# Feature interaction over 16 blocks: a lane-permuted layout of the bilinear buffer, and output stores of odd blocks spread over all 128 staging partitions

A Trainium2 kernel in raw Bass, reviewed for correctness before it was run.

## The reference

~~~python
import numpy as np
import jax
import jax.numpy as jnp
def _softmax(x, axis=-1):
    return jax.nn.softmax(x, axis=axis)
def _gelu(x):
    return jax.nn.gelu(x, approximate=True)
def _silu(x):
    return jax.nn.silu(x)
def _sigmoid(x):
    return jax.nn.sigmoid(x)
def _layernorm(x, axis=-1, eps=1e-05):
    m = jnp.mean(x, axis=axis, keepdims=True)
    v = jnp.var(x, axis=axis, keepdims=True)
    return (x - m) / jnp.sqrt(v + eps)
def _scatter_add(tgt, idx, src, axis=0):
    return tgt.at[idx].add(src)
def _segment_sum(src, seg, n):
    return jax.ops.segment_sum(src, seg, n)
kernel_name = 'mk_rec_standalone_d1_rec_r8_f1486a'
def setup_inputs(seed: int=0):
    np.random.seed(seed)
    _w = jnp.asarray
    def _rec_inputs():
        import jax
        import jax.numpy as jnp
        _rk = jax.random.key(seed)
        r_feature = -0.0002422 + 0.999987 * jax.random.normal(jax.random.fold_in(_rk, 1), (2048, 200, 64), jnp.float32)
        return r_feature
    r_feature = _rec_inputs()
    def _L0_rec_setup():
        import jax, jax.numpy as jnp
        import numpy as np
        B, F, E = (256, 200, 64)
        key = jax.random.key(seed)
        k1, k2 = jax.random.split(key)
        feature = jax.random.normal(k1, (B, F, E), dtype=jnp.float32)
        weight = 0.01 * jax.random.normal(k2, (F, E, E), dtype=jnp.float32)
        return {'feature': feature, 'weight': weight}
    _L0_rec_all = _L0_rec_setup()
    _L0_rec_in = {k: v for k, v in _L0_rec_all.items() if k in ('weight',)}
    del _L0_rec_all
    return {'r_feature': r_feature, 'L0_rec_weight': _L0_rec_in['weight']}
def reference(r_feature, L0_rec_weight):
    import jax
    import jax.numpy as jnp
    def _L0_rec_ref(feature, weight):
        import jax, jax.numpy as jnp
        import numpy as np
        B, F, E = (256, 200, 64)
        bilinear = jnp.einsum('bie,ied->bid', feature, weight)
        out = jnp.einsum('bid,bjd->bij', bilinear, feature)
        return out
    y = _L0_rec_ref(r_feature, L0_rec_weight)
    return y
_drawn_inputs = setup_inputs
def setup_inputs(seed=0):
    import zlib
    import numpy as np
    out = dict(_drawn_inputs(seed))
    spreads = {}
    factors = {}
    for name, (base, spread) in spreads.items():
        noise = np.random.default_rng([zlib.crc32(name.encode()), seed]).standard_normal(out[name].shape)
        drawn = base * np.exp(spread * noise) if base else spread * noise
        out[name] = jnp.asarray(drawn.astype(out[name].dtype))
    for name, factor in factors.items():
        out[name] = (out[name] * factor).astype(out[name].dtype)
    return out
~~~

## The kernel before

This version passed the check below.

~~~python
from contextlib import ExitStack
import concourse.bass as bass
from concourse import mybir
from concourse.alu_op_type import AluOpType as ALU
F32 = mybir.dt.float32
def feature_interaction(nc, feature, weight, out):
    B, F, E = feature.shape
    NB = 128
    BLOCKS = B // NB
    FH = F // 2
    C = 4
    R = 4
    LINES = FH // C
    GROUPS = [8] * (FH // 8) + [FH % 8]
    NG = len(GROUPS)
    QUADS = NB // R
    PB = 2
    SETS_B = NB // PB
    XSLOTS = 2
    TILES = 4
    OSLOTS = 10
    WSLOTS = 4
    FA = FH // 16 * 16
    APART = 4
    TOP = FA + APART * (FH - FA - 1) + 1
    BUNDLES = [range(2 * v, 2 * v + 2) for v in range(NG // 2 - 1)] + [range(NG // 2 * 2 - 2, NG)]
    NV = len(BUNDLES)
    XPAIRS = max(sum(GROUPS[u] for u in bundle) for bundle in BUNDLES)
    assert 2 * E == 128 and B % NB == 0 and FH % 8 == C and R == 2 * PB
    assert PB * F <= 512 and OSLOTS % 2 == 0 and TOP <= NB
    feature_v = feature.rearrange("b f e -> b (f e)")
    weight_v = weight.rearrange("(m h) e d -> h e m d", h=2)
    out_v = out.rearrange("b (m h) j -> m b (h j)", h=2)
    transposed_at = {3: 0, 9: 1, 19: 2, 29: 3, 40: 4, 50: 5}
    weighed_at = {9: 0, 19: 1, 29: 2, 40: 3, 50: 4, 59: 5}
    assert sorted(transposed_at.values()) == sorted(weighed_at.values()) == list(range(NV))
    assert all(s // 2 + WSLOTS - 1 >= min(2 * BUNDLES[v][-1] + 1, LINES - 1) for s, v in transposed_at.items())
    assert all(PB * (s + 1) >= (8 * BUNDLES[v][-1] + 8 if v + 1 < NV else TOP) for s, v in weighed_at.items())
    uses = []
    for u in BUNDLES[0]:
        uses.append(("transposes", u))
    for v in range(NV):
        if v + 1 < NV:
            uses += [("transposes", u) for u in BUNDLES[v + 1]]
        uses += [("bilinear", u) for u in BUNDLES[v]]
    for n in range(BLOCKS):
        for s in range(SETS_B):
            uses.append(("scores", n * SETS_B + s))
            if n + 1 < BLOCKS and s in transposed_at:
                uses += [("transposes", (n + 1) * NG + u) for u in BUNDLES[transposed_at[s]]]
            if n + 1 < BLOCKS and s in weighed_at:
                uses += [("bilinear", (n + 1) * NG + u) for u in BUNDLES[weighed_at[s]]]
    turn = {use: k for k, use in enumerate(uses)}
    ctx = ExitStack()
    with ctx:
        def sbuf(name, shape):
            return ctx.enter_context(nc.sbuf_tensor(name, shape, F32))
        def sem(name):
            return ctx.enter_context(nc.semaphore(name))
        w = sbuf("w", [128, FH, E])
        ident = sbuf("ident", [128, 128])
        x = sbuf("x", [128, XSLOTS, 2 * E * XPAIRS])
        xt = sbuf("xt", [128, QUADS, QUADS, C, R])
        bl = sbuf("bl", [128, NB, NB])
        win = sbuf("win", [128, WSLOTS, R, F + 1])
        staging = sbuf("staging", [TOP, OSLOTS, PB, 2, F])
        ps = [ctx.enter_context(nc.psum_tensor(f"ps{q}", [128, 2, 512], F32)) for q in range(TILES)]
        w_loaded = [sem(f"w_loaded{i}") for i in range(NG)]
        x_loaded = [sem(f"x_loaded{i}") for i in range(XSLOTS)]
        ident_zero = sem("ident_zero")
        ident_ready = sem("ident_ready")
        transposed = sem("transposed")
        xt_stored = sem("xt_stored")
        bilinear_done = sem("bilinear_done")
        bl_stored = sem("bl_stored")
        own_filled = sem("own_filled")
        win_filled = sem("win_filled")
        scores_done = sem("scores_done")
        staged_act = sem("staged_act")
        staged_dve = sem("staged_dve")
        out_written = [sem(f"out_written{i}") for i in range(OSLOTS)]
        rest_written = [sem(f"rest_written{i}") for i in range(OSLOTS // 2)]
        margin_zero = sem("margin_zero")
        block = ctx.enter_context(nc.Block())
        def tile_of(what, at):
            return ps[turn[what, at] % TILES]
        def transpose_tile(n, u):
            cells = tile_of("transposes", n * NG + u)[:].rearrange("p l (k c r) -> p l k c r", c=C, r=R)
            return cells[:, 0:GROUPS[u] // C]
        def bilinear_tile(n, u):
            return tile_of("bilinear", n * NG + u)
        def line_of_xt(n, t):
            return xt[:, t, :, :, :] if n % 2 == 0 else xt[:, :, t, :, :]
        def group_of_xt(n, u):
            lines = slice(2 * u, 2 * u + GROUPS[u] // C)
            if n % 2 == 0:
                return xt[:, lines].rearrange("p l k c r -> p k l (c r)")
            return xt[:, :, lines].rearrange("p k l c r -> p k l (c r)")
        def quad_of_xt(n, k):
            return xt[:, 0:LINES, k, :, :] if n % 2 == 0 else xt[:, k, 0:LINES, :, :]
        def places_of(u):
            return slice(8 * u, 8 * u + GROUPS[u]) if 8 * u < FA else slice(FA, TOP, APART)
        def group_of_bl(n, u):
            return bl[:, places_of(u), :] if n % 2 == 0 else bl[:, :, places_of(u)]
        def row_of_bl(n, b):
            return bl[:, b, 0:TOP] if n % 2 else bl[:, 0:TOP, b]
        def staged_by_dve(s):
            return s % 3 == 2
        def wait_staged(engine, s):
            by_dve = (s + 1) // 3
            if staged_by_dve(s):
                engine.wait_ge(staged_dve, by_dve)
            else:
                engine.wait_ge(staged_act, s + 1 - by_dve)
        def wait_tile(engine, what, at):
            k = turn[what, at] - TILES
            if k < 0:
                return
            before, then = uses[k]
            if before == "transposes":
                engine.wait_ge(xt_stored, then + 1)
            elif before == "bilinear":
                engine.wait_ge(bl_stored, then + 1)
            else:
                wait_staged(engine, then)
        @block.sync
        def _(sp):
            def load_x(at):
                n, v = at // NV, at % NV
                if at >= XSLOTS:
                    before = at - XSLOTS
                    sp.wait_ge(transposed, before // NV * NG + BUNDLES[before % NV][-1] + 1)
                first, size = 16 * E * BUNDLES[v][0], 2 * E * sum(GROUPS[u] for u in BUNDLES[v])
                sp.dma_start(x[:, at % XSLOTS, 0:size],
                             feature_v[n * NB:(n + 1) * NB, first:first + size]
                             ).then_inc(x_loaded[at % XSLOTS], 16)
            def load_w(u):
                ms = slice(8 * u, 8 * u + GROUPS[u])
                for h in range(2):
                    sp.dma_start(w[64 * h:64 * h + 64, ms, :], weight_v[h, :, ms, :]).then_inc(w_loaded[u], 16)
            def store(s):
                slot = s % OSLOTS
                wait_staged(sp, s)
                sp.dma_start(out_v[0:FA, PB * s:PB * (s + 1), :], staging[0:FA, slot]
                             ).then_inc(out_written[slot], 16)
            for v in range(NV + XSLOTS):
                load_x(v)
                if v < NV:
                    for u in BUNDLES[v]:
                        load_w(u)
            for n in range(BLOCKS):
                for s in range(SETS_B):
                    store(n * SETS_B + s)
                    if s - 2 in transposed_at:
                        at = (n + 1) * NV + transposed_at[s - 2] + XSLOTS
                        if at < BLOCKS * NV:
                            load_x(at)
            for slot in range(OSLOTS):
                uses = (BLOCKS * SETS_B - slot + OSLOTS - 1) // OSLOTS
                sp.wait_ge(out_written[slot], 16 * uses)
                if slot % 2:
                    sp.wait_ge(rest_written[slot // 2], 16 * uses)
        @block.gpsimd
        def _(pool):
            nc.gpsimd.memset(ident[:], 0.0).then_inc(ident_zero, 1)
            pool.wait_ge(ident_zero, 1)
            nc.gpsimd.affine_select(out=ident[:], in_=ident[:], compare_op=ALU.not_equal, fill=1.0,
                                    base=0, pattern=[[-1, 128]], channel_multiplier=1
                                    ).then_inc(ident_ready, 1)
            def store_rest(s):
                slot = s % OSLOTS
                wait_staged(pool, s - 1)
                wait_staged(pool, s)
                nc.gpsimd.dma_start(out_v[FA:FH, PB * (s - 1):PB * (s + 1), :],
                                    staging[FA:TOP:APART, slot - 1:slot + 1].rearrange("p s b h j -> p (s b) (h j)")
                                    ).then_inc(rest_written[slot // 2], 16)
            for s in range(1, BLOCKS * SETS_B, 2):
                store_rest(s)
        @block.tensor
        def _(pe):
            def transposes(n, u):
                v = min(u // 2, NV - 1)
                at = n * NV + v
                if u == BUNDLES[v][0]:
                    pe.wait_ge(x_loaded[at % XSLOTS], 16 * (at // XSLOTS + 1))
                wait_tile(pe, "transposes", n * NG + u)
                for c in range(GROUPS[u]):
                    m = 8 * (u - BUNDLES[v][0]) + c
                    last = nc.tensor.transpose(transpose_tile(n, u)[:, c // C, :, c % C, :],
                                               x[:, at % XSLOTS, 2 * E * m:2 * E * (m + 1)], ident[:])
                last.then_inc(transposed, 1)
            def bilinear(n, u):
                pe.wait_ge(xt_stored, n * NG + u + 1)
                if n == 0:
                    pe.wait_ge(w_loaded[u], 32)
                wait_tile(pe, "bilinear", n * NG + u)
                for c in range(GROUPS[u]):
                    m = 8 * u + c
                    for h in range(2):
                        last = nc.tensor.matmul(bilinear_tile(n, u)[64 * h:64 * h + 64, c // 4, NB * (c % 4):NB * (c % 4 + 1)],
                                                w[64 * h:64 * h + 64, m, :],
                                                line_of_xt(n, m // C)[64 * h:64 * h + 64, :, m % C, :],
                                                start=True, stop=True)
                last.then_inc(bilinear_done, 1)
            def scores(n, k, i):
                s = n * SETS_B + 2 * k + i
                if k == 0 and i == 0:
                    pe.wait_ge(bl_stored, (n + 1) * NG)
                if i == 0:
                    pe.wait_ge(win_filled, n * QUADS + k + 1)
                tile = tile_of("scores", s)
                wait_tile(pe, "scores", s)
                for b in range(PB):
                    for h in range(2):
                        last = nc.tensor.matmul(tile[0:TOP, h, F * b:F * (b + 1)],
                                                row_of_bl(n, R * k + PB * i + b)[64 * h:64 * h + 64],
                                                win[64 * h:64 * h + 64, (n * QUADS + k) % WSLOTS, PB * i + b,
                                                    1 - h:1 - h + F],
                                                start=True, stop=True)
                last.then_inc(scores_done, 1)
            pe.wait_ge(ident_ready, 1)
            for u in BUNDLES[0]:
                transposes(0, u)
            for v in range(NV):
                if v + 1 < NV:
                    for u in BUNDLES[v + 1]:
                        transposes(0, u)
                for u in BUNDLES[v]:
                    bilinear(0, u)
            for n in range(BLOCKS):
                for s in range(SETS_B):
                    scores(n, s // 2, s % 2)
                    if n + 1 < BLOCKS and s in transposed_at:
                        for u in BUNDLES[transposed_at[s]]:
                            transposes(n + 1, u)
                    if n + 1 < BLOCKS and s in weighed_at:
                        for u in BUNDLES[weighed_at[s]]:
                            bilinear(n + 1, u)
        def stage(engine, copy, staged, s):
            slot = s % OSLOTS
            engine.wait_ge(scores_done, s + 1)
            used = s // OSLOTS
            if used:
                engine.wait_ge(out_written[slot], 16 * used)
                engine.wait_ge(rest_written[slot // 2], 16 * used)
            copy(staging[:, slot, :, :, :].rearrange("p b h j -> p h b j"),
                 tile_of("scores", s)[0:TOP, :, 0:PB * F].rearrange("p h (b j) -> p h b j", j=F)
                 ).then_inc(staged, 1)
        @block.scalar
        def _(act):
            def store_xt(n, u):
                act.wait_ge(transposed, n * NG + u + 1)
                lines = GROUPS[u] // C
                if n:
                    act.wait_ge(bilinear_done, n * NG)
                    act.wait_ge(own_filled, (n - 1) * QUADS + 2 * u + lines)
                nc.scalar.copy(group_of_xt(n, u), transpose_tile(n, u).rearrange("p l k c r -> p k l (c r)")
                               ).then_inc(xt_stored, 1)
            def store_bl(n, u):
                act.wait_ge(bilinear_done, n * NG + u + 1)
                if n:
                    after = 8 * u + GROUPS[u] if 8 * u < FA else TOP
                    act.wait_ge(scores_done, (n - 1) * SETS_B + (after + PB - 1) // PB)
                cells = "p (c b) -> p c b" if n % 2 == 0 else "p (c b) -> p b c"
                weighed = bilinear_tile(n, u)[:].rearrange("p a c -> p (a c)")[:, 0:NB * GROUPS[u]]
                nc.scalar.copy(group_of_bl(n, u), weighed.rearrange(cells, b=NB)).then_inc(bl_stored, 1)
            act.wait_ge(margin_zero, 3)
            for u in BUNDLES[0]:
                store_xt(0, u)
            for v in range(NV):
                if v + 1 < NV:
                    for u in BUNDLES[v + 1]:
                        store_xt(0, u)
                for u in BUNDLES[v]:
                    store_bl(0, u)
            for n in range(BLOCKS):
                for s in range(SETS_B):
                    if not staged_by_dve(n * SETS_B + s):
                        stage(act, nc.scalar.copy, staged_act, n * SETS_B + s)
                    if n + 1 < BLOCKS and s in transposed_at:
                        for u in BUNDLES[transposed_at[s]]:
                            store_xt(n + 1, u)
                    if n + 1 < BLOCKS and s in weighed_at:
                        for u in BUNDLES[weighed_at[s]]:
                            store_bl(n + 1, u)
        @block.vector
        def _(dve):
            def fill_own(q):
                n, k = q // QUADS, q % QUADS
                if k == 0:
                    dve.wait_ge(xt_stored, (n + 1) * NG)
                if q >= WSLOTS:
                    dve.wait_ge(scores_done, 2 * (q - WSLOTS) + 2)
                nc.vector.tensor_copy(win[:, q % WSLOTS, :, 1:F + 1:2].rearrange("p r (g c) -> p r g c", c=C),
                                      quad_of_xt(n, k).rearrange("p g c r -> p r g c")
                                      ).then_inc(own_filled, 1)
            def fill_other(q):
                dve.wait_ge(own_filled, q + 1)
                slot = q % WSLOTS
                nc.vector.tensor_copy(win[64:128, slot, :, 0:F:2], win[0:64, slot, :, 1:F + 1:2])
                nc.vector.tensor_copy(win[0:64, slot, :, 2:F + 1:2], win[64:128, slot, :, 1:F + 1:2]
                                      ).then_inc(win_filled, 1)
            nc.vector.memset(bl[:, FA:TOP, :], 0.0).then_inc(margin_zero, 1)
            nc.vector.memset(bl[:, 0:FA, FA:TOP], 0.0).then_inc(margin_zero, 1)
            nc.vector.memset(bl[:, TOP:NB, FA:TOP], 0.0).then_inc(margin_zero, 1)
            LAST = BLOCKS * QUADS
            for q in range(WSLOTS - 1):
                fill_own(q)
                if q:
                    fill_other(q - 1)
            for q in range(LAST):
                if q + WSLOTS - 1 < LAST:
                    fill_own(q + WSLOTS - 1)
                if q + WSLOTS - 2 < LAST:
                    fill_other(q + WSLOTS - 2)
                for s in (2 * q, 2 * q + 1):
                    if staged_by_dve(s):
                        stage(dve, nc.vector.tensor_copy, staged_dve, s)
def kernel(r_feature, L0_rec_weight):
    import numpy as np
    import concourse.bacc as bacc
    from concourse.bass_utils import run_bass_kernel_spmd
    nc = bacc.Bacc("TRN2", target_bir_lowering=False, num_devices=1, dynamic_dma_scratch_size=2048)
    feature = np.ascontiguousarray(r_feature)
    weight = np.ascontiguousarray(L0_rec_weight)
    B, F, _ = feature.shape
    feature_dram = nc.dram_tensor("feature_dram", feature.shape, F32, kind="ExternalInput").ap()
    weight_dram = nc.dram_tensor("weight_dram", weight.shape, F32, kind="ExternalInput").ap()
    out_dram = nc.dram_tensor("out_dram", (B, F, F), F32, kind="ExternalOutput").ap()
    feature_interaction(nc, feature_dram, weight_dram, out_dram)
    done = run_bass_kernel_spmd(nc, [{"feature_dram": feature, "weight_dram": weight}], core_ids=[0])
    return done.results[0]["out_dram"]
~~~

## The change

In odd blocks, row pair m of the scores is moved to partition 4*(m % 32) + m // 32. Each group of 32 output rows then leaves from partitions spread over the whole of SBUF, in one DMA per group for two sets at a time. The buffer `bl` is reused in place by alternating blocks, so even blocks store batch b under the same permutation, and a group's columns are still freed in the order in which the scores consume them. Even blocks keep their old output layout and stores, and new semaphores `spread_written` track the stores of odd blocks.

~~~diff
--- before.py
+++ after.py
@@ -22,13 +22,14 @@
     WSLOTS = 4
     FA = FH // 16 * 16
     APART = 4
     TOP = FA + APART * (FH - FA - 1) + 1
+    LANES = NB // APART
     BUNDLES = [range(2 * v, 2 * v + 2) for v in range(NG // 2 - 1)] + [range(NG // 2 * 2 - 2, NG)]
     NV = len(BUNDLES)
     XPAIRS = max(sum(GROUPS[u] for u in bundle) for bundle in BUNDLES)
     assert 2 * E == 128 and B % NB == 0 and FH % 8 == C and R == 2 * PB
-    assert PB * F <= 512 and OSLOTS % 2 == 0 and TOP <= NB
+    assert PB * F <= 512 and OSLOTS % 2 == 0 and TOP <= NB and FA % LANES == 0 and LANES % 8 == 0
     feature_v = feature.rearrange("b f e -> b (f e)")
     weight_v = weight.rearrange("(m h) e d -> h e m d", h=2)
     out_v = out.rearrange("b (m h) j -> m b (h j)", h=2)
     transposed_at = {3: 0, 9: 1, 19: 2, 29: 3, 40: 4, 50: 5}
@@ -62,9 +63,9 @@
         x = sbuf("x", [128, XSLOTS, 2 * E * XPAIRS])
         xt = sbuf("xt", [128, QUADS, QUADS, C, R])
         bl = sbuf("bl", [128, NB, NB])
         win = sbuf("win", [128, WSLOTS, R, F + 1])
-        staging = sbuf("staging", [TOP, OSLOTS, PB, 2, F])
+        staging = sbuf("staging", [NB, OSLOTS, PB, 2, F])
         ps = [ctx.enter_context(nc.psum_tensor(f"ps{q}", [128, 2, 512], F32)) for q in range(TILES)]
         w_loaded = [sem(f"w_loaded{i}") for i in range(NG)]
         x_loaded = [sem(f"x_loaded{i}") for i in range(XSLOTS)]
         ident_zero = sem("ident_zero")
@@ -79,8 +80,9 @@
         staged_act = sem("staged_act")
         staged_dve = sem("staged_dve")
         out_written = [sem(f"out_written{i}") for i in range(OSLOTS)]
         rest_written = [sem(f"rest_written{i}") for i in range(OSLOTS // 2)]
+        spread_written = [sem(f"spread_written{i}") for i in range(OSLOTS // 2)]
         margin_zero = sem("margin_zero")
         block = ctx.enter_context(nc.Block())
         def tile_of(what, at):
             return ps[turn[what, at] % TILES]
@@ -97,16 +99,25 @@
                 return xt[:, lines].rearrange("p l k c r -> p k l (c r)")
             return xt[:, :, lines].rearrange("p k l c r -> p k l (c r)")
         def quad_of_xt(n, k):
             return xt[:, 0:LINES, k, :, :] if n % 2 == 0 else xt[:, k, 0:LINES, :, :]
-        def places_of(u):
-            return slice(8 * u, 8 * u + GROUPS[u]) if 8 * u < FA else slice(FA, TOP, APART)
+        by_lane = bl[:].rearrange("p z (a d) -> p z d a", d=APART)
         def group_of_bl(n, u):
-            return bl[:, places_of(u), :] if n % 2 == 0 else bl[:, :, places_of(u)]
+            if n % 2 == 0:
+                rows = slice(8 * u, 8 * u + GROUPS[u]) if 8 * u < FA else slice(FA, TOP, APART)
+                return bl[:, rows, :].rearrange("p c (a d) -> p c a d", d=APART)
+            first = 8 * u % LANES
+            return by_lane[:, :, 8 * u // LANES, first:first + GROUPS[u]]
         def row_of_bl(n, b):
-            return bl[:, b, 0:TOP] if n % 2 else bl[:, 0:TOP, b]
+            if n % 2:
+                return bl[:, b, :]
+            return bl[:, 0:TOP, APART * (b % LANES) + b // LANES]
+        def top(s):
+            return NB if s // SETS_B % 2 else TOP
         def staged_by_dve(s):
             return s % 3 == 2
+        def stored(s, slot, odd):
+            return sum(t % OSLOTS == slot and t // SETS_B % 2 == odd for t in range(s + 1))
         def wait_staged(engine, s):
             by_dve = (s + 1) // 3
             if staged_by_dve(s):
                 engine.wait_ge(staged_dve, by_dve)
@@ -142,25 +153,37 @@
                 slot = s % OSLOTS
                 wait_staged(sp, s)
                 sp.dma_start(out_v[0:FA, PB * s:PB * (s + 1), :], staging[0:FA, slot]
                              ).then_inc(out_written[slot], 16)
+            def store_spread(s):
+                slot = s % OSLOTS
+                wait_staged(sp, s - 1)
+                wait_staged(sp, s)
+                for j in range(FA // LANES):
+                    sp.dma_start(out_v[LANES * j:LANES * (j + 1), PB * (s - 1):PB * (s + 1), :],
+                                 staging[j:NB:APART, slot - 1:slot + 1].rearrange("p s b h j -> p (s b) (h j)")
+                                 ).then_inc(spread_written[slot // 2], 16)
             for v in range(NV + XSLOTS):
                 load_x(v)
                 if v < NV:
                     for u in BUNDLES[v]:
                         load_w(u)
             for n in range(BLOCKS):
                 for s in range(SETS_B):
-                    store(n * SETS_B + s)
+                    if n % 2 == 0:
+                        store(n * SETS_B + s)
+                    elif s % 2:
+                        store_spread(n * SETS_B + s)
                     if s - 2 in transposed_at:
                         at = (n + 1) * NV + transposed_at[s - 2] + XSLOTS
                         if at < BLOCKS * NV:
                             load_x(at)
             for slot in range(OSLOTS):
-                uses = (BLOCKS * SETS_B - slot + OSLOTS - 1) // OSLOTS
-                sp.wait_ge(out_written[slot], 16 * uses)
+                last = BLOCKS * SETS_B - 1
+                sp.wait_ge(out_written[slot], 16 * stored(last, slot, 0))
                 if slot % 2:
-                    sp.wait_ge(rest_written[slot // 2], 16 * uses)
+                    sp.wait_ge(spread_written[slot // 2], 16 * FA // LANES * stored(last, slot, 1))
+                    sp.wait_ge(rest_written[slot // 2], 16 * (stored(last, slot, 0) + stored(last, slot, 1)))
         @block.gpsimd
         def _(pool):
             nc.gpsimd.memset(ident[:], 0.0).then_inc(ident_zero, 1)
             pool.wait_ge(ident_zero, 1)
@@ -170,10 +193,13 @@
             def store_rest(s):
                 slot = s % OSLOTS
                 wait_staged(pool, s - 1)
                 wait_staged(pool, s)
+                rest = slice(FA, TOP, APART)
+                if s // SETS_B % 2:
+                    rest = slice(FA // LANES, FA // LANES + APART * (FH - FA - 1) + 1, APART)
                 nc.gpsimd.dma_start(out_v[FA:FH, PB * (s - 1):PB * (s + 1), :],
-                                    staging[FA:TOP:APART, slot - 1:slot + 1].rearrange("p s b h j -> p (s b) (h j)")
+                                    staging[rest, slot - 1:slot + 1].rearrange("p s b h j -> p (s b) (h j)")
                                     ).then_inc(rest_written[slot // 2], 16)
             for s in range(1, BLOCKS * SETS_B, 2):
                 store_rest(s)
         @block.tensor
@@ -211,9 +237,9 @@
                 tile = tile_of("scores", s)
                 wait_tile(pe, "scores", s)
                 for b in range(PB):
                     for h in range(2):
-                        last = nc.tensor.matmul(tile[0:TOP, h, F * b:F * (b + 1)],
+                        last = nc.tensor.matmul(tile[0:top(s), h, F * b:F * (b + 1)],
                                                 row_of_bl(n, R * k + PB * i + b)[64 * h:64 * h + 64],
                                                 win[64 * h:64 * h + 64, (n * QUADS + k) % WSLOTS, PB * i + b,
                                                     1 - h:1 - h + F],
                                                 start=True, stop=True)
@@ -238,14 +264,18 @@
                             bilinear(n + 1, u)
         def stage(engine, copy, staged, s):
             slot = s % OSLOTS
             engine.wait_ge(scores_done, s + 1)
-            used = s // OSLOTS
-            if used:
-                engine.wait_ge(out_written[slot], 16 * used)
-                engine.wait_ge(rest_written[slot // 2], 16 * used)
-            copy(staging[:, slot, :, :, :].rearrange("p b h j -> p h b j"),
-                 tile_of("scores", s)[0:TOP, :, 0:PB * F].rearrange("p h (b j) -> p h b j", j=F)
+            before = s - OSLOTS
+            if before >= 0:
+                odd = before // SETS_B % 2
+                if odd:
+                    engine.wait_ge(spread_written[slot // 2], 16 * FA // LANES * stored(before, slot, 1))
+                else:
+                    engine.wait_ge(out_written[slot], 16 * stored(before, slot, 0))
+                engine.wait_ge(rest_written[slot // 2], 16 * (before // OSLOTS + 1))
+            copy(staging[0:top(s), slot, :, :, :].rearrange("p b h j -> p h b j"),
+                 tile_of("scores", s)[0:top(s), :, 0:PB * F].rearrange("p h (b j) -> p h b j", j=F)
                  ).then_inc(staged, 1)
         @block.scalar
         def _(act):
             def store_xt(n, u):
@@ -258,14 +288,15 @@
                                ).then_inc(xt_stored, 1)
             def store_bl(n, u):
                 act.wait_ge(bilinear_done, n * NG + u + 1)
                 if n:
-                    after = 8 * u + GROUPS[u] if 8 * u < FA else TOP
+                    after = 8 * u + GROUPS[u] if n % 2 or 8 * u < FA else TOP
                     act.wait_ge(scores_done, (n - 1) * SETS_B + (after + PB - 1) // PB)
-                cells = "p (c b) -> p c b" if n % 2 == 0 else "p (c b) -> p b c"
+                cells = "p (c d a) -> p c a d" if n % 2 == 0 else "p (c b) -> p b c"
                 weighed = bilinear_tile(n, u)[:].rearrange("p a c -> p (a c)")[:, 0:NB * GROUPS[u]]
-                nc.scalar.copy(group_of_bl(n, u), weighed.rearrange(cells, b=NB)).then_inc(bl_stored, 1)
-            act.wait_ge(margin_zero, 3)
+                sizes = {"d": APART, "a": LANES} if n % 2 == 0 else {"b": NB}
+                nc.scalar.copy(group_of_bl(n, u), weighed.rearrange(cells, **sizes)).then_inc(bl_stored, 1)
+            act.wait_ge(margin_zero, 1)
             for u in BUNDLES[0]:
                 store_xt(0, u)
             for v in range(NV):
                 if v + 1 < NV:
@@ -299,11 +330,9 @@
                 slot = q % WSLOTS
                 nc.vector.tensor_copy(win[64:128, slot, :, 0:F:2], win[0:64, slot, :, 1:F + 1:2])
                 nc.vector.tensor_copy(win[0:64, slot, :, 2:F + 1:2], win[64:128, slot, :, 1:F + 1:2]
                                       ).then_inc(win_filled, 1)
-            nc.vector.memset(bl[:, FA:TOP, :], 0.0).then_inc(margin_zero, 1)
-            nc.vector.memset(bl[:, 0:FA, FA:TOP], 0.0).then_inc(margin_zero, 1)
-            nc.vector.memset(bl[:, TOP:NB, FA:TOP], 0.0).then_inc(margin_zero, 1)
+            nc.vector.memset(bl[:, FA:NB, :], 0.0).then_inc(margin_zero, 1)
             LAST = BLOCKS * QUADS
             for q in range(WSLOTS - 1):
                 fill_own(q)
                 if q:
~~~

## The check

The check is the build for the chip, then a run in the instruction-level simulator with its race detector on. The run must end, and the outputs must be finite and agree with the reference within bounds. The ways it can end:

A. it passes
B. a data race: two accesses to the same memory (SBUF, PSUM or DRAM) that nothing orders, a PSUM bank conflict among them
C. a semaphore race: a wait that different increments can meet, or an increment or clear that is not ordered with a wait and can change what the wait sees
D. deadlock or hang: instructions wait on each other for ever, whether the build finds the cycle, the simulator stops, or the run times out
E. NaN or inf turns up in an output or on the way
F. wrong values: finite, but they differ from the reference by more than the check allows
G. a read of memory that was never written or still holds another tile's data, or an access out of bounds
H. the build refuses the kernel: no space, an operand or instruction that the hardware rules do not allow, or a check of the builder such as low-precision accumulation
I. the chip stops the program with an error

## The review, before the run

Constants: FA=96, TOP=109, LANES=32, NG=13, 64 sets per block, 16 blocks, OSLOTS=10.

**`bl` layout.** An even block writes `"p (c d a) -> p c a d"` into `"p c (a d) -> p c a d"`. Batch b=32d+a therefore lands at column 4a+d, which is the column `APART * (b % LANES) + b // LANES` that `row_of_bl` reads. An odd block writes `by_lane[:, :, 8 * u // LANES, first:...]`, which puts m at 4*(m%32)+m//32. Group 12 takes columns 3, 7, 11, 15. Shapes agree: [128,8,32,4] on both sides for even, [128,128,8] for odd, with at most three free dims, as `store_xt` already has.

**`bl` reuse.**
- Odd group u overwrites exactly the columns of batches 8u to 8u+7 of the even block before. `after = 8u + GROUPS[u]` waits for those scores. For u=12, after=100 gives 50 sets, so batches 0 to 99 are consumed.
- Even group u overwrites whole rows, which are the odd block's batches. For u=12 the last row is 108. TOP=109 gives 55 sets, so batches 0 to 109 are consumed.
- The schedule meets these waits: the bundle with u=12 comes at s=59.
- The odd columns written are now interleaved with columns the PE still reads, for example 65, 69, … against column 74 for batch 82. No element is shared. `fill_other` already mixes even and odd elements of one slot with no wait between its copies, so element-exact tracking is the likely rule.

**Uninitialised reads.** Odd scores read all 128 columns of row b.
- Columns of m<100 are fresh.
- Columns of batches 100 to 127 hold values from the previous even block in rows 0–95, 96, 100, 104 and 108. In the other rows they hold zeros from `memset(bl[:, FA:NB, :])`.
- Block 0 reads rows 0 to 108, and the same memset covers the gaps.
- One memset matches `wait_ge(margin_zero, 1)`, and the PE inherits that order through `bl_stored`.
- Stale values reach only output rows that no DMA stores.

**Output mapping.** `staging[j:NB:APART]` has 32 partitions for each of j=0,1,2, holding m=32j+a. The rest slice is 3:16:4, which is m=96 to 99. A stop past the last step is already used in `2:F + 1:2`. Sets are paired within a block because 64 is even, and odd s gives an odd slot.

**Staging and semaphores.** Each spread pair adds three times 16 to one semaphore, and `16 * FA // LANES` is 48.
- s=74 (slot 4): before=64 is odd, and the wait is 48 on `spread_written[2]`, raised by the store at s=65.
- s=128 (slot 8): before=118, six uses, 288, raised at s=69, 79, …, 119.
- s=138: before=128 is even, and `out_written[8]` must reach 16*7, which the six stores of block 0 plus s=128 give.
- `rest_written` still needs 16*(s//10).
- No later increment can come early, because the next spread on a pair waits for both of its stages, and each of those, or across an even block the stages in between, waited first. The final waits equal the totals.
- Cross-engine overwrites of staging rows that no DMA reads stay ordered: stage, store issue, completion, next stage.

**Deadlock.** In odd blocks the SP stores only at odd s. `load_x` at s=42 waits for transposes issued after scores 40, and the SP has by then seen set 41 staged. A slot needs only the store of the pair ten sets back.

**PSUM.** Matmuls write and copies read `0:top(s)` of the same tile, and `wait_tile` is unchanged. M=128 is legal; h still selects the bank.

**Space.** Staging keeps its bytes per partition; 109 partitions already reserved all 128. Five semaphores are added, for 47 in all.

**Numerics.** The products and their order are unchanged.

**Least trust.** `store_bl` in odd blocks deserves the least, because its stride-4 columns lie among columns still being read. The parity counts in `stage` come next. Both close with the numbers above.

A 87%, B 5%, C 2%, D 1%, E 0.5%, F 2%, G 1%, H 1%, I 0.5%.

Forecast: A.

## The result

The version passed the check. It also gave the right result on a Trainium2 chip.

## Which parts matter

Each of these was run through the same check:

- the change without its part at lines 153 to 162 (from `store(n * SETS_B + s)`) of the kernel before: deadlocked ("DeadlockException: Deadlock detected! / simulate(): machine quiescent with 37 timeline(s) still parked — deadlock: /   core 0 I-15410: parked on SemWait { wait: SyncWait { sync_type: semaphore, id: 143, ant_name: Some("spread_written2"), wait_mode: sem_ge_imm, wait_value: Some(48), wait_reg: None }, receive_overhead_ns: 4 }")
- the change without its part at lines 242 to 305 (from `used = s // OSLOTS`) of the kernel before: was refused by the build ("AssertionError: tensor_copy partition size mismatch: AP[0] has 128 partitions, AP[1] has 109 partitions /   line 356, in kernel: feature_interaction(nc, feature_dram, weight_dram, out_dram) /   line 275, in feature_interaction: @block.scalar")

## Why

The version passed the check and gave the right result on a chip. The places below could have broken it.

**Semaphores of the odd stores.** The first 96 row pairs of an odd block's pair of sets leave in three DMAs from `range(FA // LANES)`. All three raise one semaphore, `spread_written[slot // 2]`, so a pair is worth 48, and `16 * FA // LANES` is 48. The next three DMAs on that semaphore are issued only after both stages of the next pair. Within a block each of those stages has itself waited for the earlier 48, and across an even block the stages in between have, so no later increment can fill the count early.

`stage` picks its semaphore from the parity of the block of `before = s - OSLOTS`, the set that last used the slot, and not from `s`. At set 128 the slot was last used by set 118, which is in the odd block 1, and the wait is 6 * 48 = 288 on `spread_written[4]`. Taking the parity of the block of `s` would have waited on the wrong semaphore at every change of block (not run).

The first run with a part left out supports the wait itself, though not the choice of `before` over `s`, since at sets 74 and 75 both are in block 1. That part is the SP's choice of store together with the final waits. Without it, `store` runs for every set and raises only `out_written`. `store_spread` stands above the loop and is never called, so no instruction raises `spread_written`.

The parked wait was on `spread_written2` for 48, which is a count of one in the pair of slots 4 and 5. That fits `before` 64 or 65, so the waiter is the stage of set 74 (VectorE, 74 % 3 = 2) or of set 75 (ScalarE). The message does not say which. So the stages of block 1 do wait on the new semaphore, and the new stores alone raise it.

**Partition counts.** Staging grew to 128 partitions, and the sets of odd blocks fill all of them. `0:top(s)` stands on the matmul output, the copy's source and its destination. The second run with a part left out kept `staging[:, slot]` against a source of 109 partitions, and the build refused it. That run ended at this mismatch, so it says nothing about the waits, `store_bl` or the memset that it also took out.

**Layout of `bl`.** Even blocks put batch b = 32d + a in column 4a + d, and `row_of_bl` reads `APART * (b % LANES) + b // LANES`, the same column. Odd blocks put pair m in column 4(m % 32) + m // 32. Group u of an odd block therefore overwrites exactly the columns of batches 8u to 8u+7 of the block before (96 to 99 for group 12). Swapping `%` and `//` in `row_of_bl` would have read other batches (not run).

**Reuse of `bl`.** `store_bl` waits on `scores_done`: for group 12, 50 sets in odd blocks and 55 in even ones, where the last row is 108. On this schedule `bilinear_done` already gives much of this order. The PE issues group 12's bilinear after the scores of set 59, and the PSUM page of the Trainium skill says matmuls complete in program order. Whether the check would pass without the `scores_done` wait was not run.

**Columns without fresh data.** Odd scores read whole rows, so columns 19, 23, … 127 hold old values. The even block before wrote rows 0–95, 96, 100, 104 and 108, and `memset(bl[:, FA:NB, :], 0.0)` covers the rest. Stopping that memset at `TOP` would leave rows 109 to 127 unwritten in those columns when block 1 reads them (not run). The output rows made from stale columns land on partitions that no DMA stores.

The pass does not show what the relayout gains in time, nor which of these lines the check would miss one at a time.

## On a chip

On a chip the increments of the three DMAs of a pair can interleave, and the Trainium skill's page "DMA: Bandwidth & Descriptors" says that only the full count means all data has landed; by the code every wait on `spread_written` is for whole multiples of 48. The version was also run on a Trainium2 chip and was right there. Its speed on the chip rests on nothing shown.

## The review in hindsight

The forecast was right. The deciding steps were the counts at the block boundaries, "s=74 (slot 4): before=64 is odd, and the wait is 48 on `spread_written[2]`". The deadlock of the version without the new store calls names that semaphore and that value.

One argument was weaker than it needed to be. For the interleaved columns the review leaned on `fill_other`, which runs on a single engine, and called element-exact tracking "the likely rule". The kernel before had a closer precedent across two engines: ScalarE wrote `bl[:, :, places_of(u)]` while the PE could still read `bl[:, 0:TOP, b]` for later batches. Those two patterns share rows 0 to 108 with disjoint columns, and that version passed, so the 5% on a race had firmer ground to be lowered.

The review also gave the `scores_done` waits as what protects `bl`. It said that the schedule meets these waits, but not that the PE's order behind `bilinear_done` therefore already covers those scores.

## What to carry to other kernels

When stores are split by parity, choose the semaphore and the count from the last user of the slot, and work out the first trips after each change of parity by number. When several DMAs share one semaphore, wait for the full sum of their increments and check that no increment of the next batch can fill the count early. When a buffer gains partitions, follow the new extent through producer, copy source and copy destination: here, keeping `staging[:, slot]` as the copy's destination against a source of 109 partitions was refused by the build, and leaving out the new store calls was a deadlock.
